# A change to a kernel

A Trainium2 kernel in raw Bass. Each change is traced through the code before it is run; then its result is given, and at the end why.

## The inputs

The reference program's inputs, by name, type and shape:

~~~text
dense_ctx: float32 [512, 16]
ids: int32 [512, 32]
tbl_0: float32 [1250, 32]
tbl_1: float32 [12500, 32]
tbl_2: float32 [1250, 32]
tbl_3: float32 [1000, 32]
tbl_4: float32 [125000, 32]
tbl_5: float32 [1000, 32]
tbl_6: float32 [12500, 32]
tbl_7: float32 [1250, 32]
tbl_8: float32 [12500, 32]
tbl_9: float32 [12500, 32]
tbl_10: float32 [1000, 32]
tbl_11: float32 [1250, 32]
tbl_12: float32 [125000, 32]
tbl_13: float32 [12500, 32]
tbl_14: float32 [125000, 32]
tbl_15: float32 [1000, 32]
tbl_16: float32 [125000, 32]
tbl_17: float32 [1250, 32]
tbl_18: float32 [12500, 32]
tbl_19: float32 [125000, 32]
tbl_20: float32 [125000, 32]
tbl_21: float32 [12500, 32]
tbl_22: float32 [1000, 32]
tbl_23: float32 [1250, 32]
tbl_24: float32 [125000, 32]
tbl_25: float32 [1250, 32]
tbl_26: float32 [1250, 32]
tbl_27: float32 [1250, 32]
tbl_28: float32 [1250, 32]
tbl_29: float32 [1000, 32]
tbl_30: float32 [1000, 32]
tbl_31: float32 [1000, 32]
W_top1: float32 [272, 512]
b_top1: float32 [512]
W_top2: float32 [512, 256]
b_top2: float32 [256]
W_top3: float32 [256, 1]
L0_rec_filter_0: float32 [1, 1024, 128]
L0_rec_filter_1: float32 [1, 4096, 128]
~~~

## The kernel

This version passes the check below.

~~~python
from contextlib import ExitStack
import concourse.bass as bass
from concourse import mybir
ALU = mybir.AluOpType
ACT = mybir.ActivationFunctionType
F32 = mybir.dt.float32
F32R = mybir.dt.float32r
I32 = mybir.dt.int32
P = 128
def cin_tower(nc, dense_ctx, ids, tables, W_top1, b_top1, W_top2, b_top2, W_top3,
              filter_0, filter_1, eye, fold_scale, out):
    B, D_CTX = dense_ctx.shape
    F = ids.shape[1]
    D = tables[0].shape[1]
    N = filter_0.shape[2]
    H1 = W_top1.shape[1]
    H2 = W_top2.shape[1]
    BT = B // P
    DC = 4
    C = DC * P
    CPB = D // DC
    CHUNKS = BT * CPB
    ROWS = F + 16
    KT = 4
    TILES = DC * CHUNKS
    HB = C // N
    DB = 4
    AB = F // HB - DB
    A_FIELD = HB * DB
    RD, RA = 4, 2
    PR = 3
    EARLY = 3 * F // 4
    SLOTS = 8
    assert (F, D, N, B % P) == (32, 32, 128, 0) and (DB, AB) == (4, 4)
    xt = nc.dram_tensor("xt_scratch", (CHUNKS, ROWS, C), F32).ap()
    w0_mm = nc.dram_tensor("w0_second_index_twice", (F, 2 * F, N), F32).ap()
    w0_hh = nc.dram_tensor("w0_first_index_twice", (2 * F, F, N), F32).ap()
    CH = ROWS * C
    with ExitStack() as ctx:
        def sb(name, shape, dt=F32):
            return ctx.enter_context(nc.sbuf_tensor(name, shape, dt))
        def psum(name, shape):
            return ctx.enter_context(nc.psum_tensor(name, shape, F32))
        def sem(name):
            return ctx.enter_context(nc.semaphore(name))
        acc0 = psum("acc0", [P, C])
        xm_ps = psum("xm_ps", [P, C])
        yd = psum("yd", [P, RD, C])
        ya = psum("ya", [P, RA, C])
        identity = sb("identity", [P, P])
        halves = sb("halves", [P, 1])
        idx = sb("idx", [P, BT, F], I32)
        emb = sb("emb", [P, 2, F * D])
        emb_sorted = sb("emb_sorted", [P, CPB, F * DC])
        xt_stage = sb("xt_stage", [P, CPB, P])
        xb = sb("xb", [P, KT, C])
        xm = sb("xm", [P, C])
        x16 = sb("x16", [3 * F, 2, C])
        whole = sb("whole", [P, 2, C])
        small = sb("small", [3 * F, C])
        small_split = sb("small_split", [3 * F, C], F32R)
        prev_hi = sb("prev_hi", [P, 3, C], F32R)
        prev_lo = sb("prev_lo", [P, 3, C], F32R)
        w1_hi = sb("w1_hi", [P, F, N], F32R)
        w1_lo = sb("w1_lo", [P, F, N], F32R)
        scaled = sb("scaled", [P, PR, AB * C])
        w1_raw = scaled[:].rearrange("p r c -> p (r c)")[:, 0:F * N].rearrange("p (h n) -> p h n", h=F)
        half = sb("half", [P, AB * C // 2])
        part = sb("part", [P, 2, DC, HB, N])
        acc = sb("acc", [P, 2, DC, HB, N])
        fold_a = sb("fold_a", [P, DC, 2, N])
        fold_b = sb("fold_b", [P, DC, N])
        w0 = sb("w0", [P, KT, N])
        w0_b = part[:, 0, 1].rearrange("p t n -> p (t n)").rearrange("p (t n) -> p t n", t=KT)
        w16 = part[0:3 * F, 0, 2, 0, :]
        w16_split = sb("w16_split", [3 * F, N], F32R)
        sum0 = sb("sum0", [P, C])
        sum1 = sb("sum1", [P, DC, N])
        half_sum = sb("half_sum", [P, 2, 2 * P])
        pooled0 = sb("pooled0", [P, BT, P])
        pooled1_b = sb("pooled1_b", [P, BT, P])
        pooled1 = sb("pooled1", [P, BT, P])
        ctx_in = sb("ctx_in", [P, BT, D_CTX])
        ctx_t = sb("ctx_t", [D_CTX, B])
        ctx_share = sb("ctx_share", [P, H1 // P, B])
        wt1_sb = sb("wt1_sb", [P, 2, H1])
        wt1_ctx = sb("wt1_ctx", [D_CTX, H1])
        wt2_sb = sb("wt2_sb", [P, H1 // P, H2])
        wt3_sb = sb("wt3_sb", [P, H2 // P])
        bt1_sb = sb("bt1_sb", [P, H1 // P])
        bt2_sb = sb("bt2_sb", [P, H2 // P])
        tower_ps = [yd[:, 0, :], yd[:, 1, :], yd[:, 2, :], yd[:, 3, :]]
        h1 = part[:, 0].rearrange("p q i n -> p q (i n)")
        h1_sum = part[:, 1].rearrange("p q i n -> p q (i n)")
        h2 = xb[:, 0:H2 // P, :]
        y = small[0:1, :]
        ids_loaded = sem("ids_loaded")
        later_ids_loaded = sem("later_ids_loaded")
        consts_loaded = sem("consts_loaded")
        w0_doubled = sem("w0_doubled")
        w0_loaded = sem("w0_loaded")
        w1_loaded = sem("w1_loaded")
        tower_loaded = sem("tower_loaded")
        w0_folded = sem("w0_folded")
        w_hi_ready = sem("w_hi_ready")
        w_lo_ready = sem("w_lo_ready")
        gathered_first = sem("gathered_first")
        gathered = [sem(f"gathered_{t}") for t in range(BT)]
        sorted_d = sem("sorted_d")
        xt_first_written = sem("xt_first_written")
        xt_written = sem("xt_written")
        xm_loaded = sem("xm_loaded")
        xb_loaded = sem("xb_loaded")
        x16_loaded = sem("x16_loaded")
        xm_in_psum = sem("xm_in_psum")
        product_ready = sem("product_ready")
        whole_used = sem("whole_used")
        small_ready = sem("small_ready")
        small_hi_ready = sem("small_hi_ready")
        small_lo_ready = sem("small_lo_ready")
        l0_done = sem("l0_done")
        prev_hi_ready = sem("prev_hi_ready")
        prev_lo_ready = sem("prev_lo_ready")
        summed0 = sem("summed0")
        a_ready = sem("a_ready")
        a_used = sem("a_used")
        d_ready = sem("d_ready")
        d_used = sem("d_used")
        halved = sem("halved")
        part_ready = sem("part_ready")
        fin_a = sem("fin_a")
        fin_b = sem("fin_b")
        summed1 = sem("summed1")
        folded0 = sem("folded0")
        folded1 = sem("folded1")
        pooled1_turned = sem("pooled1_turned")
        pooled1_ready = sem("pooled1_ready")
        ctx_turned = sem("ctx_turned")
        ctx_ready = sem("ctx_ready")
        ctx_mm = sem("ctx_mm")
        ctx_share_ready = sem("ctx_share_ready")
        tower_sum = sem("tower_sum")
        tower_mm = sem("tower_mm")
        tower_relu = sem("tower_relu")
        y_ready = sem("y_ready")
        y_written = sem("y_written")
        TURN_LEAD, TURN_SLOT = 2, 2
        def turns_before(c):
            return 2 * (1 + sum(1 for bt in range(1, BT) if bt * CPB - TURN_LEAD < c))
        def a_number(c, q, j):
            n = turns_before(c) + AB * (DC * c + q) + j
            if c + TURN_LEAD in [bt * CPB for bt in range(1, BT)] and 2 * q + j // 2 >= TURN_SLOT:
                n += 2
            return n
        def turn_number(bt):
            c = bt * CPB - TURN_LEAD
            return 0 if bt == 0 else turns_before(c) + AB * DC * c + 2 * TURN_SLOT
        def d_number(c, q, j):
            return DB * DC * c + 2 * DB * (q // 2) + 2 * j + q % 2
        def scale_of(c, q, h):
            at = h * D + DC * (c % CPB) + q
            return emb[:, (c // CPB) % 2, at:at + 1]
        def dram(tensor, offset, dims):
            return bass.AP(tensor.tensor, offset, dims)
        block = ctx.enter_context(nc.Block())
        @block.sync
        def _(sp):
            sp.dma_start(idx[:, 0, :], ids[0:P, :]).then_inc(ids_loaded, 16)
            sp.dma_start(identity[:], eye).then_inc(consts_loaded, 16)
            sp.dma_start(halves[:], fold_scale).then_inc(consts_loaded, 16)
            sp.dma_start(ctx_in[:], dense_ctx.rearrange("(t p) f -> p t f", p=P)).then_inc(consts_loaded, 16)
            sp.dma_start(idx[:, 1:BT, :], ids[P:B, :].rearrange("(t p) f -> p t f", p=P)).then_inc(later_ids_loaded, 16)
            for h in range(0, F, HB):
                sp.dma_start(w1_raw[:, h:h + HB, :], dram(filter_1, h * N * N, [[N, P], [N * N, HB], [1, N]])).then_inc(
                    w1_loaded, 16)
            def write_xt(bt, start, stop, done=xt_written):
                at = (bt * CPB + start) * CH
                piece = xt_stage[:, start:stop, :]
                sp.dma_start(dram(xt, at, [[P, P], [CH, stop - start], [1, P]]), piece).then_inc(done, 16)
                sp.dma_start(dram(xt, at + F * C, [[P, 64], [CH, stop - start], [1, P]]), piece[0:64]).then_inc(done, 16)
            def load_l0(c):
                at = c * CH
                if c > 0:
                    sp.wait_ge(xm_in_psum, c)
                sp.dma_start(xm[:], dram(xt, at, [[C, F], [0, 4], [1, C]])).then_inc(xm_loaded, 16)
                if c > 0:
                    sp.wait_ge(product_ready, KT * c)
                sp.dma_start(xb[:], dram(xt, at, [[C, F], [KT * C, 4], [1, KT * C]])).then_inc(xb_loaded, 16)
                if c > 0:
                    sp.wait_ge(small_ready, c)
                for s in range(2):
                    sp.dma_start(x16[:, s, :], dram(xt, at + 16 * C * s, [[0, 3], [C, F], [1, C]])).then_inc(
                        x16_loaded, 16)
            sp.wait_ge(a_used, 1)
            write_xt(0, 0, 2, xt_first_written)
            sp.wait_ge(xt_first_written, 32)
            load_l0(0)
            load_l0(1)
            sp.wait_ge(a_used, 2)
            write_xt(0, 2, 4)
            write_xt(0, 4, CPB)
            sp.wait_ge(xt_written, 64)
            for c in range(2, CHUNKS):
                bt = c // CPB
                if c % CPB == 0:
                    sp.wait_ge(a_used, turn_number(bt) + 2)
                    write_xt(bt, 0, 4)
                    write_xt(bt, 4, CPB)
                    sp.wait_ge(xt_written, 64 * (bt + 1))
                load_l0(c)
            sp.wait_ge(y_ready, 1)
            sp.dma_start(out.rearrange("b o -> o b"), y).then_inc(y_written, 16)
            sp.wait_ge(y_written, 16)
        @block.gpsimd
        def _(pool):
            def gather(bt, f, done):
                pool.indirect_dma_start(
                    emb[:, bt % 2, D * f:D * (f + 1)], None, tables[f],
                    bass.IndirectOffsetOnAxis(ap=idx[:, bt, f:f + 1], axis=0)).then_inc(done, 16)
            pool.wait_ge(ids_loaded, 16)
            for f in range(EARLY):
                gather(0, f, gathered_first)
            for f in range(EARLY, F):
                gather(0, f, gathered[0])
            pool.wait_ge(later_ids_loaded, 16)
            for f in range(16):
                gather(1, f, gathered[1])
            def sum_tile(c, q):
                n = DC * c + q
                pool.wait_ge(a_used, a_number(c, q, AB - 1) + 1)
                if n > 0:
                    pool.wait_ge(part_ready, n)
                piece = scaled[:, n % PR, :]
                pool.tensor_tensor(half[:], piece[:, 0:AB * C // 2], piece[:, AB * C // 2:AB * C], ALU.add).then_inc(halved, 1)
                if c > 1:
                    pool.wait_ge(d_used, d_number(c - 2, q, 0) + 1)
                pool.wait_ge(halved, n + 1)
                pool.tensor_tensor(part[:, c % 2, q].rearrange("p i n -> p (i n)"), half[:, 0:C], half[:, C:2 * C],
                                   ALU.add).then_inc(part_ready, 1)
            def fold0(bt):
                pool.wait_ge(summed0, CPB * (bt + 1))
                pool.tensor_tensor(half_sum[:, 0, :], sum0[:, 0:2 * P], sum0[:, 2 * P:C], ALU.add).then_inc(folded0, 1)
                pool.wait_ge(folded0, 2 * bt + 1)
                pool.tensor_tensor(pooled0[:, bt, :], half_sum[:, 0, 0:P], half_sum[:, 0, P:2 * P], ALU.add).then_inc(folded0, 1)
            def fold1(bt):
                pool.wait_ge(summed1, CPB * (bt + 1))
                pool.tensor_tensor(half_sum[:, 1, :].rearrange("p (q n) -> p q n", q=2), sum1[:, 0:2, :], sum1[:, 2:4, :],
                                   ALU.add).then_inc(folded1, 1)
                pool.wait_ge(folded1, 2 * bt + 1)
                pool.tensor_tensor(pooled1_b[:, bt, :], half_sum[:, 1, 0:P], half_sum[:, 1, P:2 * P], ALU.add).then_inc(folded1, 1)
            def small_product(c):
                pool.wait_ge(x16_loaded, 32 * (c + 1))
                if c > 0:
                    pool.wait_ge(small_lo_ready, c)
                pool.tensor_tensor(small[:], x16[:, 0, :], x16[:, 1, :], ALU.mult).then_inc(small_ready, 1)
            def gathers_of(c):
                if c < 4:
                    return [(1, f) for f in range(16 + 4 * c, 20 + 4 * c)]
                bt, k = (c - 1) // CPB + 1, (c - 1) % CPB
                if bt < 2 or bt >= BT or k >= 5:
                    return []
                return [(bt, f) for f in range(F * k // 5, F * (k + 1) // 5)]
            small_product(0)
            for c in range(CHUNKS):
                some = gathers_of(c)
                for q in range(DC):
                    sum_tile(c, q)
                    for bt, f in some[len(some) * q // DC:len(some) * (q + 1) // DC]:
                        if f == 0 and bt >= 2:
                            pool.wait_ge(d_used, DB * DC * CPB * (bt - 1))
                        gather(bt, f, gathered[bt])
                    if q == 0 and c + 1 < CHUNKS:
                        small_product(c + 1)
                    if q == 1 and c % CPB == CPB - 1:
                        fold0(c // CPB)
                    if q == 2 and c % CPB == 2 and c > 2:
                        fold1(c // CPB - 1)
            fold1(BT - 1)
        @block.scalar
        def _(act):
            for r in range(2):
                act.dma_start(dram(w0_mm, r * F * N, [[2 * F * N, F], [1, F * N]]),
                              dram(filter_0, 0, [[F * N, F], [1, F * N]])).then_inc(w0_doubled, 16)
                act.dma_start(dram(w0_hh, r * F * F * N, [[F * N, F], [1, F * N]]),
                              dram(filter_0, 0, [[F * N, F], [1, F * N]])).then_inc(w0_doubled, 16)
            act.wait_ge(w0_doubled, 64)
            act.dma_start(w0[:], dram(w0_mm, 0, [[(2 * F + 1) * N, F], [KT * N, 4], [1, KT * N]])).then_inc(
                w0_loaded, 16)
            for t in range(KT):
                act.dma_start(w0_b[:, t, :], dram(w0_hh, t * F * N, [[(F + 1) * N, F], [KT * F * N, 4], [1, N]])
                              ).then_inc(w0_loaded, 16)
            for r in range(3):
                act.dma_start(w16[F * r:F * (r + 1)], dram(w0_mm, 16 * N, [[(2 * F + 1) * N, F], [1, N]])).then_inc(
                    w0_loaded, 16)
            act.dma_start(wt1_sb[:], W_top1[0:2 * P, :].rearrange("(t p) n -> p t n", p=P)).then_inc(tower_loaded, 16)
            act.dma_start(wt1_ctx[:], W_top1[2 * N:2 * N + D_CTX, :]).then_inc(tower_loaded, 16)
            act.dma_start(wt2_sb[:], W_top2.rearrange("(t p) n -> p t n", p=P)).then_inc(tower_loaded, 16)
            with nc.allow_non_contiguous_dma(reason="a few hundred words, once"):
                act.dma_start(wt3_sb[:], W_top3.rearrange("(t p) n -> p (t n)", p=P)).then_inc(tower_loaded, 16)
                act.dma_start(bt1_sb[:], b_top1.rearrange("(t p) -> p t", p=P)).then_inc(tower_loaded, 16)
                act.dma_start(bt2_sb[:], b_top2.rearrange("(t p) -> p t", p=P)).then_inc(tower_loaded, 16)
            act.wait_ge(w0_loaded, 16 * (KT + 4))
            act.activation(w16_split[:], w16, ACT.Copy).then_inc(w_hi_ready, 1)
            act.wait_ge(ctx_turned, 1)
            act.activation(ctx_t[:], acc0[0:D_CTX, :], ACT.Copy).then_inc(ctx_ready, 1)
            act.wait_ge(w1_loaded, 16 * (F // HB))
            for s in range(2):
                act.activation(w1_hi[:, s * F // 2:(s + 1) * F // 2, :], w1_raw[:, s * F // 2:(s + 1) * F // 2, :],
                               ACT.Copy).then_inc(w_hi_ready, 1)
            def copy_ctx_share(q):
                act.wait_ge(ctx_mm, q + 1)
                act.activation(ctx_share[:, q, :], yd[:, q % 2, :], ACT.Identity,
                               bias=bt1_sb[:, q:q + 1]).then_inc(ctx_share_ready, 1)
            act.wait_ge(tower_loaded, 16 * 6)
            for q in range(H1 // P):
                copy_ctx_share(q)
            def sort_d(bt, fields):
                act.activation(emb_sorted[:, :, DC * fields.start:DC * fields.stop].rearrange("b g (h d) -> b g h d", d=DC),
                               emb[:, bt % 2, D * fields.start:D * fields.stop].rearrange("b (h g d) -> b g h d", g=CPB, d=DC),
                               ACT.Copy).then_inc(sorted_d, 1)
            def stage_xt(bt, half_of):
                n = turn_number(bt) + half_of
                act.wait_ge(a_ready, n + 1)
                if bt > 0 and half_of == 0:
                    act.wait_ge(xt_written, 64 * bt)
                act.activation(xt_stage[:, 4 * half_of:4 * half_of + 4, :], ya[:, n % RA, :], ACT.Copy).then_inc(a_used, 1)
            def copy_xm(c):
                act.wait_ge(xm_loaded, 16 * (c + 1))
                if c > 0:
                    act.wait_ge(product_ready, KT * c)
                act.activation(xm_ps[:], xm[:], ACT.Copy).then_inc(xm_in_psum, 1)
            def small_high(c):
                act.wait_ge(small_ready, c + 1)
                if c > 0:
                    act.wait_ge(l0_done, c)
                act.activation(small_split[:], small[:], ACT.Copy).then_inc(small_hi_ready, 1)
            def prev_high(c):
                act.wait_ge(l0_done, c + 1)
                if c > 2:
                    act.wait_ge(d_ready, DB * DC * (c - 2))
                act.activation(prev_hi[:, c % 3, :], acc0[:], ACT.Relu).then_inc(prev_hi_ready, 1)
            def scale_bank(c, q, j):
                n, tile = a_number(c, q, j), DC * c + q
                act.wait_ge(a_ready, n + 1)
                if j == 0 and tile >= PR:
                    act.wait_ge(halved, tile - PR + 1)
                for i in range(HB):
                    op = act.activation(scaled[:, tile % PR, C * j + N * i:C * j + N * (i + 1)],
                                        ya[:, n % RA, N * i:N * (i + 1)], ACT.Copy,
                                        scale=scale_of(c, q, A_FIELD + HB * j + i))
                op.then_inc(a_used, 1)
            act.wait_ge(gathered_first, 16 * EARLY)
            sort_d(0, slice(0, EARLY))
            act.wait_ge(gathered[0], 16 * (F - EARLY))
            sort_d(0, slice(EARLY, F))
            stage_xt(0, 0)
            stage_xt(0, 1)
            copy_xm(0)
            small_high(0)
            prev_high(0)
            copy_xm(1)
            for c in range(CHUNKS):
                turning = c + TURN_LEAD in [bt * CPB for bt in range(1, BT)]
                for s in range(SLOTS):
                    if turning and s == TURN_SLOT:
                        stage_xt((c + TURN_LEAD) // CPB, 0)
                        stage_xt((c + TURN_LEAD) // CPB, 1)
                    for j in (2 * (s % 2), 2 * (s % 2) + 1):
                        scale_bank(c, s // 2, j)
                        if j % 2 == 0 and c + 1 < CHUNKS:
                            if s == KT:
                                small_high(c + 1)
                            if s == 6:
                                prev_high(c + 1)
                    if s == 5 and c + 2 < CHUNKS:
                        copy_xm(c + 2)
                    if turning and s == 0:
                        bt = (c + TURN_LEAD) // CPB
                        act.wait_ge(gathered[bt], 16 * F)
                        sort_d(bt, slice(0, F))
            act.wait_ge(pooled1_turned, 1)
            act.activation(pooled1[:], acc0[:].rearrange("p (t b) -> p t b", t=BT), ACT.Copy).then_inc(pooled1_ready, 1)
            for q in range(H1 // P):
                act.wait_ge(tower_sum, q + 1)
                act.activation(h1[:, q, :], h1_sum[:, q, :], ACT.Relu).then_inc(tower_relu, 1)
            act.wait_ge(tower_mm, H1 // P + H2 // P)
            for q in range(H2 // P):
                act.activation(h2[:, q, :], ya[:, q, :], ACT.Relu,
                               bias=bt2_sb[:, q:q + 1]).then_inc(tower_relu, 1)
            act.wait_ge(tower_mm, H1 // P + H2 // P + 1)
            act.activation(y, acc0[0:1, :], ACT.Copy).then_inc(y_ready, 1)
        @block.vector
        def _(dve):
            dve.wait_ge(consts_loaded, 48)
            dve.wait_ge(w0_loaded, 16 * (4 + KT))
            dve.tensor_tensor(w0[:], w0[:], w0_b, ALU.add).then_inc(w0_folded, 1)
            dve.wait_ge(w0_folded, 1)
            dve.tensor_scalar(w0[:, 0, :], w0[:, 0, :], halves[:, 0:1], None, ALU.mult).then_inc(w0_folded, 1)
            dve.wait_ge(w_hi_ready, 1)
            low_third = w16_split[2 * F:3 * F]
            dve.tensor_tensor(low_third, w16[2 * F:3 * F], low_third.bitcast(F32), ALU.subtract).then_inc(w_lo_ready, 1)
            for s in range(2):
                dve.wait_ge(w_hi_ready, 2 + s)
                fields = slice(s * F // 2, (s + 1) * F // 2)
                dve.tensor_tensor(w1_lo[:, fields, :], w1_raw[:, fields, :], w1_hi[:, fields, :].bitcast(F32),
                                  ALU.subtract).then_inc(w_lo_ready, 1)
            def product(c, k):
                n = KT * c + k
                if k == 0:
                    dve.wait_ge(xm_in_psum, c + 1)
                    dve.wait_ge(xb_loaded, 16 * (c + 1))
                if n > 1:
                    dve.wait_ge(whole_used, n - 1)
                dve.tensor_tensor(whole[:, n % 2, :], xb[:, k, :], xm_ps[:], ALU.mult).then_inc(product_ready, 1)
            def small_low(c):
                dve.wait_ge(small_hi_ready, c + 1)
                middle = small_split[F:2 * F]
                dve.tensor_tensor(middle, small[F:2 * F], middle.bitcast(F32), ALU.subtract).then_inc(small_lo_ready, 1)
            def prev_low(c):
                dve.wait_ge(prev_hi_ready, c + 1)
                dve.scalar_tensor_tensor(prev_lo[:, c % 3, :], acc0[:], 0.0, prev_hi[:, c % 3, :].bitcast(F32),
                                         ALU.max, ALU.subtract).then_inc(prev_lo_ready, 1)
            def add_to_sum0(c):
                bt = c // CPB
                if c % CPB == 0:
                    if bt > 0:
                        dve.wait_ge(folded0, 2 * bt - 1)
                    dve.tensor_scalar(sum0[:], acc0[:], 0.0, None, ALU.max).then_inc(summed0, 1)
                else:
                    dve.wait_ge(summed0, c)
                    dve.scalar_tensor_tensor(sum0[:], acc0[:], 0.0, sum0[:], ALU.max, ALU.add).then_inc(summed0, 1)
            def add_bank(c, q, j):
                n = d_number(c, q, j)
                dve.wait_ge(d_ready, n + 1)
                if j == 0:
                    dve.wait_ge(part_ready, DC * c + q + 1)
                    if c > 1:
                        dve.wait_ge(fin_a, c - 1)
                else:
                    dve.wait_ge(d_used, n - 1)
                for i in range(HB):
                    before = part[:, c % 2, q, i, :] if j == 0 else acc[:, c % 2, q, i, :]
                    op = dve.scalar_tensor_tensor(acc[:, c % 2, q, i, :], yd[:, n % RD, N * i:N * (i + 1)],
                                                  scale_of(c, q, HB * j + i), before, ALU.mult, ALU.add)
                op.then_inc(d_used, 1)
            def finish_a(c):
                dve.wait_ge(d_used, DB * DC * (c + 1))
                if c > 0:
                    dve.wait_ge(fin_b, c)
                dve.tensor_tensor(fold_a[:], acc[:, c % 2, :, 0:2, :], acc[:, c % 2, :, 2:4, :], ALU.add).then_inc(fin_a, 1)
            def finish_b(c):
                dve.wait_ge(fin_a, c + 1)
                if c > 0:
                    dve.wait_ge(summed1, c)
                dve.tensor_tensor(fold_b[:], fold_a[:, :, 0, :], fold_a[:, :, 1, :], ALU.add).then_inc(fin_b, 1)
            def finish_c(c):
                bt = c // CPB
                dve.wait_ge(fin_b, c + 1)
                if c % CPB == 0:
                    if bt > 0:
                        dve.wait_ge(folded1, 2 * bt - 1)
                    dve.tensor_scalar(sum1[:], fold_b[:], 0.0, None, ALU.max).then_inc(summed1, 1)
                else:
                    dve.wait_ge(summed1, c)
                    dve.scalar_tensor_tensor(sum1[:], fold_b[:], 0.0, sum1[:], ALU.max, ALU.add).then_inc(summed1, 1)
            for k in range(KT):
                product(0, k)
            small_low(0)
            prev_low(0)
            add_to_sum0(0)
            for c in range(CHUNKS + 1):
                for s in range(SLOTS):
                    pair, j = s // 4, s % 4
                    if c > 0:
                        add_bank(c - 1, 2 * pair, j)
                    if c + 1 < CHUNKS:
                        if s < KT:
                            product(c + 1, s)
                        if s == KT:
                            small_low(c + 1)
                    if c > 0:
                        add_bank(c - 1, 2 * pair + 1, j)
                    if s == 5 and c > 1:
                        finish_a(c - 2)
                    if s == 6:
                        if c + 1 < CHUNKS:
                            prev_low(c + 1)
                            add_to_sum0(c + 1)
                    if s == 7 and c > 1:
                        finish_b(c - 2)
                        finish_c(c - 2)
            finish_a(CHUNKS - 1)
            finish_b(CHUNKS - 1)
            finish_c(CHUNKS - 1)
            dve.wait_ge(ctx_share_ready, H1 // P)
            for q in range(H1 // P):
                dve.wait_ge(tower_mm, q + 1)
                dve.tensor_tensor(h1_sum[:, q, :], tower_ps[q], ctx_share[:, q, :], ALU.add).then_inc(tower_sum, 1)
        @block.tensor
        def _(pe):
            pe.wait_ge(consts_loaded, 48)
            for t in range(BT):
                turn = pe.transpose(acc0[0:D_CTX, P * t:P * (t + 1)], ctx_in[:, t, :], identity[:])
            turn.then_inc(ctx_turned, 1)
            pe.wait_ge(ctx_ready, 1)
            pe.wait_ge(tower_loaded, 16 * 6)
            for q in range(H1 // P):
                if q > 1:
                    pe.wait_ge(ctx_share_ready, q - 1)
                pe.matmul(yd[:, q % 2, :], wt1_ctx[:, P * q:P * (q + 1)], ctx_t[:], start=True,
                          stop=True).then_inc(ctx_mm, 1)
            def three_passes(dst, v_hi, v_lo, m_hi, m_lo, start, stop):
                pe.matmul(dst, v_hi, m_hi, start=start, stop=False)
                pe.matmul(dst, v_hi, m_lo, start=False, stop=False)
                return pe.matmul(dst, v_lo, m_hi, start=False, stop=stop)
            def turn_x(bt, half_of):
                n = turn_number(bt) + half_of
                if n >= RA:
                    pe.wait_ge(a_used, n - RA + 1)
                for q in range(4):
                    turn = pe.transpose(ya[:, n % RA, P * q:P * (q + 1)], emb_sorted[:, 4 * half_of + q, :], identity[:])
                turn.then_inc(a_ready, 1)
            def layer0(c, k):
                n = KT * c + k
                if k == 0 and c > 0:
                    pe.wait_ge(prev_hi_ready, c)
                    pe.wait_ge(summed0, c)
                pe.wait_ge(product_ready, n + 1)
                pe.matmul(acc0[:], w0[:, k, :], whole[:, n % 2, :], start=k == 0, stop=False).then_inc(whole_used, 1)
            def layer0_rest(c):
                pe.wait_ge(small_lo_ready, c + 1)
                pe.matmul(acc0[:], w16_split[:], small_split[:], start=False, stop=True).then_inc(l0_done, 1)
            def bank_a(c, q, j):
                n, fields = a_number(c, q, j), slice(A_FIELD + HB * j, A_FIELD + HB * (j + 1))
                pe.wait_ge(a_used, n - RA + 1)
                three_passes(ya[:, n % RA, :], prev_hi[:, c % 3, P * q:P * (q + 1)], prev_lo[:, c % 3, P * q:P * (q + 1)],
                             w1_hi[:, fields, :], w1_lo[:, fields, :], True, True).then_inc(a_ready, 1)
            def bank_d(c, q, j):
                n, fields = d_number(c, q, j), slice(HB * j, HB * (j + 1))
                if n >= RD:
                    pe.wait_ge(d_used, n - RD + 1)
                three_passes(yd[:, n % RD, :], prev_hi[:, c % 3, P * q:P * (q + 1)], prev_lo[:, c % 3, P * q:P * (q + 1)],
                             w1_hi[:, fields, :], w1_lo[:, fields, :], True, True).then_inc(d_ready, 1)
            pe.wait_ge(sorted_d, 2)
            turn_x(0, 0)
            turn_x(0, 1)
            pe.wait_ge(w0_folded, 2)
            pe.wait_ge(w_lo_ready, 1)
            for k in range(KT):
                layer0(0, k)
            layer0_rest(0)
            pe.wait_ge(w_lo_ready, 3)
            pe.wait_ge(ctx_share_ready, H1 // P)
            for c in range(CHUNKS + 1):
                turning = c + TURN_LEAD in [bt * CPB for bt in range(1, BT)]
                if c < CHUNKS:
                    pe.wait_ge(prev_hi_ready, c + 1)
                    pe.wait_ge(prev_lo_ready, c + 1)
                for s in range(SLOTS):
                    if turning and s == TURN_SLOT:
                        bt = (c + TURN_LEAD) // CPB
                        pe.wait_ge(sorted_d, 2 + bt)
                        turn_x(bt, 0)
                        turn_x(bt, 1)
                    for j in (2 * (s % 2), 2 * (s % 2) + 1):
                        if c > 0:
                            bank_d(c - 1, 2 * (s // 4) + j % 2, s % 4)
                        if c < CHUNKS:
                            bank_a(c, s // 2, j)
                    if c + 1 < CHUNKS:
                        if 2 <= s < 2 + KT:
                            layer0(c + 1, s - 2)
                        if s == 1 + KT:
                            layer0_rest(c + 1)
            pe.wait_ge(folded1, 2 * BT)
            for t in range(BT):
                turn = pe.transpose(acc0[:, P * t:P * (t + 1)], pooled1_b[:, t, :], identity[:])
            turn.then_inc(pooled1_turned, 1)
            pe.wait_ge(folded0, 2 * BT)
            pe.wait_ge(d_used, DB * DC * CHUNKS)
            for q in range(H1 // P):
                pe.matmul(tower_ps[q], wt1_sb[:, 0, P * q:P * (q + 1)], pooled0[:], start=True, stop=False)
            pe.wait_ge(pooled1_ready, 1)
            for q in range(H1 // P):
                pe.matmul(tower_ps[q], wt1_sb[:, 1, P * q:P * (q + 1)], pooled1[:],
                          start=False, stop=True).then_inc(tower_mm, 1)
            for t in range(H1 // P):
                pe.wait_ge(tower_relu, t + 1)
                for q in range(H2 // P):
                    mm = pe.matmul(ya[:, q, :], wt2_sb[:, t, P * q:P * (q + 1)], h1[:, t, :],
                                   start=t == 0, stop=t == H1 // P - 1)
                    if t == H1 // P - 1:
                        mm.then_inc(tower_mm, 1)
            for t in range(H2 // P):
                pe.wait_ge(tower_relu, H1 // P + t + 1)
                mm = pe.matmul(acc0[0:1, :], wt3_sb[:, t:t + 1], h2[:, t, :], start=t == 0, stop=t == H2 // P - 1)
            mm.then_inc(tower_mm, 1)
def kernel(**inputs):
    import numpy as np
    import concourse.bacc as bacc
    from concourse.bass_utils import run_bass_kernel_spmd
    nc = bacc.Bacc("TRN2", target_bir_lowering=False, num_devices=1)
    arrays = {}
    def given(name, a):
        arrays[f"in_{name}"] = np.ascontiguousarray(a)
        a = arrays[f"in_{name}"]
        return nc.dram_tensor(f"in_{name}", a.shape, mybir.dt.from_np(a.dtype), kind="ExternalInput").ap()
    n_fields = inputs["ids"].shape[1]
    scale = np.ones((P, 1), np.float32)
    scale[::4] = 0.5
    args = [given("dense_ctx", inputs["dense_ctx"]), given("ids", inputs["ids"]),
            [given(f"tbl_{f}", inputs[f"tbl_{f}"]) for f in range(n_fields)]]
    args += [given(n, inputs[n]) for n in ("W_top1", "b_top1", "W_top2", "b_top2", "W_top3",
                                           "L0_rec_filter_0", "L0_rec_filter_1")]
    args += [given("eye", np.eye(P, dtype=np.float32)), given("fold_scale", scale)]
    y = nc.dram_tensor("y", (inputs["ids"].shape[0], 1), F32, kind="ExternalOutput").ap()
    cin_tower(nc, *args, y)
    r = run_bass_kernel_spmd(nc, [arrays], core_ids=[0])
    return r.results[0]["y"]
~~~

## The check

Each version is built for the chip and then run in the instruction-level simulator with its race detector on. The run must end, and the outputs must be finite and agree with the reference within bounds. A version can fail by a data race, a semaphore race, a deadlock, NaN or inf, wrong values, a read of memory that it has not written, or a refusal by the build. The simulator fills memory that was never written with NaN and refuses most reads of bytes that still belong to an earlier tile. The race detector takes semaphore waits and drains, with what follows from them, as order. Queue order serves between TensorE's matmuls and transposes, except in the row-tile case below; on another engine it does not order a compute instruction's write after an earlier compute instruction's read, whatever the distance. It also counts as data races, when nothing orders them, two engines on one PSUM bank and 32-partition quadrant, reads included; two matmuls from different row tiles of one tiling mode into one bank and quadrant; and two Pool instructions in which different Q7 cores both read or both write the same 16 partitions, the cores being counted from each operand's start partition. A wait on an engine's compute instruction covers its earlier compute instructions. Most reads of SBUF or PSUM bytes last written under another tensor's name are refused, padding included.

## Change 1, to the kernel above

~~~diff
--- before.py
+++ after.py
@@ -30,8 +30,10 @@
     RD, RA = 4, 2
     PR = 3
     EARLY = 3 * F // 4
+    EARLY_NEXT = 20
+    GATHER_CHUNKS = 20
     SLOTS = 8
-    assert (F, D, N, B % P) == (32, 32, 128, 0) and (DB, AB) == (4, 4)
+    assert (F, D, N, B % P) == (32, 32, 128, 0) and (DB, AB, RD) == (4, 4, 4)
     xt = nc.dram_tensor("xt_scratch", (CHUNKS, ROWS, C), F32).ap()
     w0_mm = nc.dram_tensor("w0_second_index_twice", (F, 2 * F, N), F32).ap()
     w0_hh = nc.dram_tensor("w0_first_index_twice", (2 * F, F, N), F32).ap()
@@ -50,7 +52,7 @@
         identity = sb("identity", [P, P])
         halves = sb("halves", [P, 1])
         idx = sb("idx", [P, BT, F], I32)
-        emb = sb("emb", [P, 2, F * D])
+        emb = sb("emb", [P, BT, F * D])
         emb_sorted = sb("emb_sorted", [P, CPB, F * DC])
         xt_stage = sb("xt_stage", [P, CPB, P])
         xb = sb("xb", [P, KT, C])
@@ -67,16 +69,14 @@
         w1_raw = scaled[:].rearrange("p r c -> p (r c)")[:, 0:F * N].rearrange("p (h n) -> p h n", h=F)
         half = sb("half", [P, AB * C // 2])
         part = sb("part", [P, 2, DC, HB, N])
-        acc = sb("acc", [P, 2, DC, HB, N])
-        fold_a = sb("fold_a", [P, DC, 2, N])
-        fold_b = sb("fold_b", [P, DC, N])
+        acc = sb("acc", [P, 2, N])
         w0 = sb("w0", [P, KT, N])
         w0_b = part[:, 0, 1].rearrange("p t n -> p (t n)").rearrange("p (t n) -> p t n", t=KT)
         w16 = part[0:3 * F, 0, 2, 0, :]
         w16_split = sb("w16_split", [3 * F, N], F32R)
         sum0 = sb("sum0", [P, C])
-        sum1 = sb("sum1", [P, DC, N])
-        half_sum = sb("half_sum", [P, 2, 2 * P])
+        sum1 = sb("sum1", [P, BT, 2, N])
+        half_sum = sb("half_sum", [P, 2 * P])
         pooled0 = sb("pooled0", [P, BT, P])
         pooled1_b = sb("pooled1_b", [P, BT, P])
         pooled1 = sb("pooled1", [P, BT, P])
@@ -125,11 +125,9 @@
         a_ready = sem("a_ready")
         a_used = sem("a_used")
         d_ready = sem("d_ready")
-        d_used = sem("d_used")
         halved = sem("halved")
         part_ready = sem("part_ready")
-        fin_a = sem("fin_a")
-        fin_b = sem("fin_b")
+        chained = sem("chained")
         summed1 = sem("summed1")
         folded0 = sem("folded0")
         folded1 = sem("folded1")
@@ -155,11 +153,14 @@
         def turn_number(bt):
             c = bt * CPB - TURN_LEAD
             return 0 if bt == 0 else turns_before(c) + AB * DC * c + 2 * TURN_SLOT
+        PAIR_STEPS = 2 * HB * DB + HB - 1
         def d_number(c, q, j):
             return DB * DC * c + 2 * DB * (q // 2) + 2 * j + q % 2
+        def chain_count(pair, j, i, t):
+            return PAIR_STEPS * pair + 2 * (HB * j + i) + t + 1
         def scale_of(c, q, h):
             at = h * D + DC * (c % CPB) + q
-            return emb[:, (c // CPB) % 2, at:at + 1]
+            return emb[:, c // CPB, at:at + 1]
         def dram(tensor, offset, dims):
             return bass.AP(tensor.tensor, offset, dims)
         block = ctx.enter_context(nc.Block())
@@ -215,7 +216,7 @@
         def _(pool):
             def gather(bt, f, done):
                 pool.indirect_dma_start(
-                    emb[:, bt % 2, D * f:D * (f + 1)], None, tables[f],
+                    emb[:, bt, D * f:D * (f + 1)], None, tables[f],
                     bass.IndirectOffsetOnAxis(ap=idx[:, bt, f:f + 1], axis=0)).then_inc(done, 16)
             pool.wait_ge(ids_loaded, 16)
             for f in range(EARLY):
@@ -223,7 +224,7 @@
             for f in range(EARLY, F):
                 gather(0, f, gathered[0])
             pool.wait_ge(later_ids_loaded, 16)
-            for f in range(16):
+            for f in range(EARLY_NEXT):
                 gather(1, f, gathered[1])
             def sum_tile(c, q):
                 n = DC * c + q
@@ -233,49 +234,40 @@
                 piece = scaled[:, n % PR, :]
                 pool.tensor_tensor(half[:], piece[:, 0:AB * C // 2], piece[:, AB * C // 2:AB * C], ALU.add).then_inc(halved, 1)
                 if c > 1:
-                    pool.wait_ge(d_used, d_number(c - 2, q, 0) + 1)
+                    pool.wait_ge(chained, PAIR_STEPS * (2 * (c - 2) + q // 2 + 1))
                 pool.wait_ge(halved, n + 1)
                 pool.tensor_tensor(part[:, c % 2, q].rearrange("p i n -> p (i n)"), half[:, 0:C], half[:, C:2 * C],
                                    ALU.add).then_inc(part_ready, 1)
             def fold0(bt):
                 pool.wait_ge(summed0, CPB * (bt + 1))
-                pool.tensor_tensor(half_sum[:, 0, :], sum0[:, 0:2 * P], sum0[:, 2 * P:C], ALU.add).then_inc(folded0, 1)
+                pool.tensor_tensor(half_sum[:], sum0[:, 0:2 * P], sum0[:, 2 * P:C], ALU.add).then_inc(folded0, 1)
                 pool.wait_ge(folded0, 2 * bt + 1)
-                pool.tensor_tensor(pooled0[:, bt, :], half_sum[:, 0, 0:P], half_sum[:, 0, P:2 * P], ALU.add).then_inc(folded0, 1)
-            def fold1(bt):
-                pool.wait_ge(summed1, CPB * (bt + 1))
-                pool.tensor_tensor(half_sum[:, 1, :].rearrange("p (q n) -> p q n", q=2), sum1[:, 0:2, :], sum1[:, 2:4, :],
-                                   ALU.add).then_inc(folded1, 1)
-                pool.wait_ge(folded1, 2 * bt + 1)
-                pool.tensor_tensor(pooled1_b[:, bt, :], half_sum[:, 1, 0:P], half_sum[:, 1, P:2 * P], ALU.add).then_inc(folded1, 1)
+                pool.tensor_tensor(pooled0[:, bt, :], half_sum[:, 0:P], half_sum[:, P:2 * P], ALU.add).then_inc(folded0, 1)
             def small_product(c):
                 pool.wait_ge(x16_loaded, 32 * (c + 1))
                 if c > 0:
                     pool.wait_ge(small_lo_ready, c)
                 pool.tensor_tensor(small[:], x16[:, 0, :], x16[:, 1, :], ALU.mult).then_inc(small_ready, 1)
-            def gathers_of(c):
-                if c < 4:
-                    return [(1, f) for f in range(16 + 4 * c, 20 + 4 * c)]
-                bt, k = (c - 1) // CPB + 1, (c - 1) % CPB
-                if bt < 2 or bt >= BT or k >= 5:
-                    return []
-                return [(bt, f) for f in range(F * k // 5, F * (k + 1) // 5)]
+            def small_low(c):
+                pool.wait_ge(small_hi_ready, c + 1)
+                middle = small_split[F:2 * F]
+                pool.tensor_tensor(middle, small[F:2 * F], middle.bitcast(F32), ALU.subtract).then_inc(small_lo_ready, 1)
+            later = [(bt, f) for bt in range(1, BT) for f in range(F)][EARLY_NEXT:]
+            per_tile = [len(later) * k // (DC * GATHER_CHUNKS) for k in range(DC * GATHER_CHUNKS + 1)]
             small_product(0)
+            small_low(0)
             for c in range(CHUNKS):
-                some = gathers_of(c)
+                if c + 1 < CHUNKS:
+                    small_product(c + 1)
                 for q in range(DC):
                     sum_tile(c, q)
-                    for bt, f in some[len(some) * q // DC:len(some) * (q + 1) // DC]:
-                        if f == 0 and bt >= 2:
-                            pool.wait_ge(d_used, DB * DC * CPB * (bt - 1))
-                        gather(bt, f, gathered[bt])
+                    if c < GATHER_CHUNKS:
+                        for bt, f in later[per_tile[DC * c + q]:per_tile[DC * c + q + 1]]:
+                            gather(bt, f, gathered[bt])
                     if q == 0 and c + 1 < CHUNKS:
-                        small_product(c + 1)
+                        small_low(c + 1)
                     if q == 1 and c % CPB == CPB - 1:
                         fold0(c // CPB)
-                    if q == 2 and c % CPB == 2 and c > 2:
-                        fold1(c // CPB - 1)
-            fold1(BT - 1)
         @block.scalar
         def _(act):
             for r in range(2):
@@ -316,7 +308,7 @@
                 copy_ctx_share(q)
             def sort_d(bt, fields):
                 act.activation(emb_sorted[:, :, DC * fields.start:DC * fields.stop].rearrange("b g (h d) -> b g h d", d=DC),
-                               emb[:, bt % 2, D * fields.start:D * fields.stop].rearrange("b (h g d) -> b g h d", g=CPB, d=DC),
+                               emb[:, bt, D * fields.start:D * fields.stop].rearrange("b (h g d) -> b g h d", g=CPB, d=DC),
                                ACT.Copy).then_inc(sorted_d, 1)
             def stage_xt(bt, half_of):
                 n = turn_number(bt) + half_of
@@ -368,7 +360,7 @@
                     for j in (2 * (s % 2), 2 * (s % 2) + 1):
                         scale_bank(c, s // 2, j)
                         if j % 2 == 0 and c + 1 < CHUNKS:
-                            if s == KT:
+                            if s == 2:
                                 small_high(c + 1)
                             if s == 6:
                                 prev_high(c + 1)
@@ -412,10 +404,6 @@
                 if n > 1:
                     dve.wait_ge(whole_used, n - 1)
                 dve.tensor_tensor(whole[:, n % 2, :], xb[:, k, :], xm_ps[:], ALU.mult).then_inc(product_ready, 1)
-            def small_low(c):
-                dve.wait_ge(small_hi_ready, c + 1)
-                middle = small_split[F:2 * F]
-                dve.tensor_tensor(middle, small[F:2 * F], middle.bitcast(F32), ALU.subtract).then_inc(small_lo_ready, 1)
             def prev_low(c):
                 dve.wait_ge(prev_hi_ready, c + 1)
                 dve.scalar_tensor_tensor(prev_lo[:, c % 3, :], acc0[:], 0.0, prev_hi[:, c % 3, :].bitcast(F32),
@@ -429,69 +417,54 @@
                 else:
                     dve.wait_ge(summed0, c)
                     dve.scalar_tensor_tensor(sum0[:], acc0[:], 0.0, sum0[:], ALU.max, ALU.add).then_inc(summed0, 1)
-            def add_bank(c, q, j):
-                n = d_number(c, q, j)
-                dve.wait_ge(d_ready, n + 1)
+            def add_banks(c, pair, j):
+                g = 2 * c + pair
+                n = d_number(c, 2 * pair, j)
+                dve.wait_ge(d_ready, n + 2)
                 if j == 0:
-                    dve.wait_ge(part_ready, DC * c + q + 1)
-                    if c > 1:
-                        dve.wait_ge(fin_a, c - 1)
+                    dve.wait_ge(part_ready, DC * c + 2 * pair + 2)
+                for i in range(HB):
+                    for t in range(2):
+                        q, slot = 2 * pair + t, (n + t) % RD
+                        y_part = yd[:, slot, N * i:N * (i + 1)]
+                        before = part[:, c % 2, q, 0, :] if i == j == 0 else acc[:, t, :]
+                        after = y_part if (j, i) == (DB - 1, HB - 1) else acc[:, t, :]
+                        if (i, j) != (0, 0):
+                            dve.wait_ge(chained, chain_count(g, j, i, t) - 2)
+                        elif g > 0:
+                            dve.wait_ge(chained, PAIR_STEPS * g)
+                        dve.scalar_tensor_tensor(after, y_part, scale_of(c, q, HB * j + i), before,
+                                                 ALU.mult, ALU.add).then_inc(chained, 1)
+            def finish_pair(c, pair):
+                g, bt = 2 * c + pair, c // CPB
+                slot = d_number(c, 2 * pair, DB - 1) % RD
+                total = yd[:, slot:slot + 2, N * (HB - 1):N * HB]
+                for k in range(1, HB):
+                    dve.wait_ge(chained, PAIR_STEPS * (g + 1) - HB + k)
+                    dve.tensor_tensor(total, total, part[:, c % 2, 2 * pair:2 * pair + 2, k, :], ALU.add).then_inc(chained, 1)
+                dve.wait_ge(chained, PAIR_STEPS * (g + 1))
+                if g % (2 * CPB) == 0:
+                    dve.tensor_scalar(sum1[:, bt], total, 0.0, None, ALU.max).then_inc(summed1, 1)
                 else:
-                    dve.wait_ge(d_used, n - 1)
-                for i in range(HB):
-                    before = part[:, c % 2, q, i, :] if j == 0 else acc[:, c % 2, q, i, :]
-                    op = dve.scalar_tensor_tensor(acc[:, c % 2, q, i, :], yd[:, n % RD, N * i:N * (i + 1)],
-                                                  scale_of(c, q, HB * j + i), before, ALU.mult, ALU.add)
-                op.then_inc(d_used, 1)
-            def finish_a(c):
-                dve.wait_ge(d_used, DB * DC * (c + 1))
-                if c > 0:
-                    dve.wait_ge(fin_b, c)
-                dve.tensor_tensor(fold_a[:], acc[:, c % 2, :, 0:2, :], acc[:, c % 2, :, 2:4, :], ALU.add).then_inc(fin_a, 1)
-            def finish_b(c):
-                dve.wait_ge(fin_a, c + 1)
-                if c > 0:
-                    dve.wait_ge(summed1, c)
-                dve.tensor_tensor(fold_b[:], fold_a[:, :, 0, :], fold_a[:, :, 1, :], ALU.add).then_inc(fin_b, 1)
-            def finish_c(c):
-                bt = c // CPB
-                dve.wait_ge(fin_b, c + 1)
-                if c % CPB == 0:
-                    if bt > 0:
-                        dve.wait_ge(folded1, 2 * bt - 1)
-                    dve.tensor_scalar(sum1[:], fold_b[:], 0.0, None, ALU.max).then_inc(summed1, 1)
-                else:
-                    dve.wait_ge(summed1, c)
-                    dve.scalar_tensor_tensor(sum1[:], fold_b[:], 0.0, sum1[:], ALU.max, ALU.add).then_inc(summed1, 1)
+                    dve.wait_ge(summed1, g)
+                    dve.scalar_tensor_tensor(sum1[:, bt], total, 0.0, sum1[:, bt], ALU.max, ALU.add).then_inc(summed1, 1)
             for k in range(KT):
                 product(0, k)
-            small_low(0)
             prev_low(0)
             add_to_sum0(0)
             for c in range(CHUNKS + 1):
                 for s in range(SLOTS):
-                    pair, j = s // 4, s % 4
                     if c > 0:
-                        add_bank(c - 1, 2 * pair, j)
-                    if c + 1 < CHUNKS:
-                        if s < KT:
-                            product(c + 1, s)
-                        if s == KT:
-                            small_low(c + 1)
-                    if c > 0:
-                        add_bank(c - 1, 2 * pair + 1, j)
-                    if s == 5 and c > 1:
-                        finish_a(c - 2)
-                    if s == 6:
-                        if c + 1 < CHUNKS:
-                            prev_low(c + 1)
-                            add_to_sum0(c + 1)
-                    if s == 7 and c > 1:
-                        finish_b(c - 2)
-                        finish_c(c - 2)
-            finish_a(CHUNKS - 1)
-            finish_b(CHUNKS - 1)
-            finish_c(CHUNKS - 1)
+                        add_banks(c - 1, s // 4, s % 4)
+                    if c + 1 < CHUNKS and s < KT:
+                        product(c + 1, s)
+                    if c > 0 and s % 4 == 3:
+                        finish_pair(c - 1, s // 4)
+                    if s == 6 and c + 1 < CHUNKS:
+                        prev_low(c + 1)
+                        add_to_sum0(c + 1)
+            dve.wait_ge(summed1, 2 * CHUNKS)
+            dve.tensor_tensor(pooled1_b[:], sum1[:, :, 0, :], sum1[:, :, 1, :], ALU.add).then_inc(folded1, 1)
             dve.wait_ge(ctx_share_ready, H1 // P)
             for q in range(H1 // P):
                 dve.wait_ge(tower_mm, q + 1)
@@ -537,8 +510,13 @@
                              w1_hi[:, fields, :], w1_lo[:, fields, :], True, True).then_inc(a_ready, 1)
             def bank_d(c, q, j):
                 n, fields = d_number(c, q, j), slice(HB * j, HB * (j + 1))
-                if n >= RD:
-                    pe.wait_ge(d_used, n - RD + 1)
+                g, t = 2 * c + q // 2, q % 2
+                if j >= 2:
+                    pe.wait_ge(chained, chain_count(g, j - 2, HB - 1, t))
+                elif g > 0 and j == 0:
+                    pe.wait_ge(chained, chain_count(g - 1, DB - 2, HB - 1, t))
+                elif g > 0:
+                    pe.wait_ge(summed1, g)
                 three_passes(yd[:, n % RD, :], prev_hi[:, c % 3, P * q:P * (q + 1)], prev_lo[:, c % 3, P * q:P * (q + 1)],
                              w1_hi[:, fields, :], w1_lo[:, fields, :], True, True).then_inc(d_ready, 1)
             pe.wait_ge(sorted_d, 2)
@@ -572,12 +550,11 @@
                             layer0(c + 1, s - 2)
                         if s == 1 + KT:
                             layer0_rest(c + 1)
-            pe.wait_ge(folded1, 2 * BT)
+            pe.wait_ge(folded1, 1)
             for t in range(BT):
                 turn = pe.transpose(acc0[:, P * t:P * (t + 1)], pooled1_b[:, t, :], identity[:])
             turn.then_inc(pooled1_turned, 1)
             pe.wait_ge(folded0, 2 * BT)
-            pe.wait_ge(d_used, DB * DC * CHUNKS)
             for q in range(H1 // P):
                 pe.matmul(tower_ps[q], wt1_sb[:, 0, P * q:P * (q + 1)], pooled0[:], start=True, stop=False)
             pe.wait_ge(pooled1_ready, 1)
~~~

### Trace

1. The hunks in order.
 - Constants: `EARLY_NEXT = 20`, `GATHER_CHUNKS = 20`; the assert adds RD = 4.
 - Buffers: `emb` holds BT batches. `acc` shrinks to [P, 2, N]; `fold_a` and `fold_b` go. `sum1` becomes [P, BT, 2, N] and `half_sum` [P, 2P].
 - Semaphores: `d_used`, `fin_a`, `fin_b` go; `chained` comes, with `PAIR_STEPS` and `chain_count`.
 - Pool: gathers are respread, the `part` wait moves to `chained`, `fold1` goes, `small_product` moves earlier, and `small_low` arrives from VectorE.
 - ScalarE: `small_high` moves from slot 4 to slot 2.
 - VectorE: `add_banks` and `finish_pair` replace `add_bank` and the three finishes; one fold writes `pooled1_b`.
 - TensorE: `bank_d` waits on `chained`/`summed1`; the tail waits `folded1 >= 1`.

2. Space and shapes. `acc0` viewed with t=BT gives BT = 4, so CPB = 8 and CHUNKS = 32. Growth per partition is 8 KiB for `emb` and 2 KiB for `sum1`; `acc` gives back 15 KiB, the folds 6 KiB and `half_sum` 1 KiB. The total falls.

3. Does `chained` count as its formula says? `PAIR_STEPS` = 32 + 3 = 35. `add_banks` increments once per (i, t): 8 per j, 32 per pair; `finish_pair` adds 3. For g = 0, j = 0 the values are 1..8; (j=1, i=0, t=0) waits `chain_count - 2` = 7, the last op of t = 0. The first op of pair g waits 35g, so `acc` is rewritten only after its last read. In `finish_pair` the waits are 35g + 32, 33, 34, then 35(g+1). Only VectorE increments it. The chain is consistent, ending at 64 × 35 = 2240.

4. Are the PSUM banks of `yd` safe? `d_number` gives slots 0,1 for even j and 2,3 for odd j. TensorE at j = 2, t waits `chain_count(g, 0, 3, t)`, the last use of slot t. At j = 3 it waits the same for j = 1. For the next pair, j = 0 waits `chain_count(g - 1, 2, 3, t)`, and j = 1 waits `summed1 >= g`, which follows every access to `total` in slots 2,3. While t = 1's last op runs, TensorE may write only the t = 0 bank. At g = 0, `ctx_share_ready` covers the earlier ScalarE reads. No conflict here.

5. Are the VectorE operands legal? Each op has one PSUM input (`y_part` or `total`) and one SBUF input, with fp32 output to PSUM. `total` spans two banks through a later dim; the Trainium skill's SBUF page describes such a step as landing in the next bank of the same partition. Accepted.

6. Are the values right? For each t, `acc` starts from `part[..., 0, :]`, adds 16 scaled fields, and then adds `part` k = 1..3; ReLU follows per (chunk, q). That is the old sum in another order. `sum1[:, bt]` is set at g = 0, 16, 32, 48 and added to elsewhere; the final add over t yields [P, 4, 128]. The result agrees apart from rounding.

7. Is `part` overwritten early? Pool at (c, q) waits 35(2(c-2) + q//2 + 1), which includes that pair's three `part` adds. At the tail, `h1_sum` overwrites `part[:, 1]` after VectorE waited `summed1 >= 64`. The removed TensorE `d_used` wait is replaced by `folded1 >= 1`, itself after `summed1 >= 64`; the tower matmuls into `yd` come later on that queue. Closed.

8. Gathers: `later` has 96 - 20 = 76 entries over 80 tiles. Batch 2 ends near tile 47 (chunk 11), before its sort at chunk 14; batch 3 ends by chunk 19, before chunk 22. Batch slots are no longer reused, so the removed `d_used` wait has nothing left to guard.

9. Deadlock? For chunk c, Pool's `small_low(c+1)` follows `sum_tile(c, 0)` and waits for ScalarE's slot 2. That needs `small_product(c+1)`, issued on Pool before `sum_tile(c, 0)`, and `l0_done >= c+1`, from the preceding iteration. TensorE needs `small_lo_ready` at slot 5 only. TensorE at slot 5 also needs `summed1` from VectorE's slot 3, whose `product(c+1, 3)` needs layer-0 matmuls of TensorE's slots 2 and 3. No cycle.

10. `small_low` on Pool: what are its neighbours? The op is `pool.tensor_tensor(middle, small[F:2 * F], middle.bitcast(F32), ALU.subtract)`, with every operand on partitions 32..63. Counted from the operand's start partition, core 0 takes 32..47 and core 1 takes 48..63. Every other Pool `tensor_tensor` starts at partition 0, so there core 2 takes 32..47 and core 3 takes 48..63. The check counts different cores writing, or reading, the same 16 partitions in two unordered Pool instructions. The Trainium skill's GPSIMD page says consecutive Pool instructions are not a barrier between the cores, so queue order does not help. Which pairs have a wait?

11. First pair: `small_product(0)` then `small_low(0)`. The latter waits `small_hi_ready >= 1`, set after ScalarE waited `small_ready >= 1`; ordered. `small_product(1)` then waits `small_lo_ready >= 1`; ordered too.

12. Next, in chunk 0: `sum_tile(0, 0)` ends with the `part` add (128 partitions, `part_ready` = 1), and `small_low(1)` follows, waiting only `small_hi_ready >= 2`. That increment follows `small_ready >= 2`, from `small_product(1)` before the tile, plus `l0_done >= 1` and earlier ScalarE work. ScalarE by slot 2 has waited for no `halved` (tiles 0 and 1 are below PR = 3) and never waits for `part_ready`. So core 2 may still write 32..47 of `part` while core 0 writes 32..47 of `small_split`. Nothing orders them.

13. The other side: `sum_tile(0, 1)` waits `a_used` for bank (0, 1, 3), from ScalarE's slot 3, and `part_ready >= 1`. Neither implies `small_lo_ready >= 2`: TensorE consumes that at slot 5. So the `half` add is also unordered with `small_low(1)`, sharing partitions 32..63 for reads and writes with the cores shifted by two. A middle trip, c = 10, has the same pattern: ScalarE's `halved` waits concern only older tiles, and `small_low(11)` is awaited by neither neighbour. For c = 31 no `small_low` is issued.

14. Ranking: `chained`, the PSUM slots, `part` reuse, gathers and tail all close. The remaining fault is the unordered partition-32 Pool op among partition-0 Pool ops, met first in chunk 0 between the `part` add of tile 0 and `small_low(1)`. It rests on missing waits, so it recurs in every chunk up to 30. The forecast is a data race.

Verdict before the run: it fails with a data race (chance of passing: 12 in 100).

### Result

The version failed with a data race.

~~~text
RaceCondition: Serialization hazard (Pool instruction with Q7 core 2 reading SBUF partitions 32-47 then Pool instruction with Q7 core 0 reading SBUF partitions 32-47): the earlier instruction completes at semaphore $112 >= 320 and engine Pool has only waited for $112 >= 0 when the current instruction issues; two Q7 cores both reading, or both writing, the same 16 SBUF partitions at the same time can corrupt data and hang the Pool engine (seen on trn2 hardware). Make the Pool engine wait for the earlier instruction's completion before it issues the current one.
Earlier instruction:
I-476 :  PL DMACopy out=[dt.float32@emb_set+1632:[[4096, 128], [1, 32]]] in=[dt.float32@in_tbl_19_set:[[32, 125000], [1, 32]], dt.int32@idx_set+51:[[128, 128], [1, 1]], R[Pool_last_index_474]] queue=qPoolDynamic mode=Copy oob_is_err=True cce_op=AluOpType.bypass single_packet=False ant_dge_precooked=False  update:S[gathered_1]+=16
Current instruction:
I-480 :  PL TensorTensor wait:S[small_hi_ready]>=1 out=[dt.float32r@small_split_set+16384:[[512, 32], [1, 512]]] in=[dt.float32@small_set+16384:[[512, 32], [1, 512]], dt.float32@small_split_set+16384:[[512, 32], [1, 512]]] op=AluOpType.subtract  update:S[small_lo_ready]++1
~~~

## Trying a fix

Step 10 found it. I-480 is `small_low(0)`, with core 0 on partitions 32-47; I-476 is `gather(1, 19)`, the twentieth on `gathered_1` (16 x 20 = 320), with core 2 reading `idx` there. Starting `small_low` at partition 0 aligns all pairs.

~~~diff
--- before.py
+++ after.py
@@ -251,6 +251,6 @@
             def small_low(c):
                 pool.wait_ge(small_hi_ready, c + 1)
-                middle = small_split[F:2 * F]
-                pool.tensor_tensor(middle, small[F:2 * F], middle.bitcast(F32), ALU.subtract).then_inc(small_lo_ready, 1)
+                first = small_split[0:F]
+                pool.tensor_tensor(first, small[0:F], first.bitcast(F32), ALU.subtract).then_inc(small_lo_ready, 1)
             later = [(bt, f) for bt in range(1, BT) for f in range(F)][EARLY_NEXT:]
             per_tile = [len(later) * k // (DC * GATHER_CHUNKS) for k in range(DC * GATHER_CHUNKS + 1)]
~~~

All Pool operands now start at partition 0, so each core keeps its own 16 partitions. The thirds of `small` are equal, and `w16_split` holds high, high, low: rows ordered low, high, high give the same three products. No count or space changes. The risk is a second fault in the `chained` counts or the PSUM banks that this early stop hid; recounting them finds none, so a pass is likely. Chance of passing: 83 in 100.

The patched version passed the check.

The passing run confirms the realigned operands and shows no second fault in the simulator; the patched version was not run on a chip. The patch cures the fault: each Q7 core has the same partitions in `small_low` as in the other Pool instructions. It adds no wait and gives up nothing of the change, since the subtract stays on Pool. The printed Pool code shows no other operand off partition 0.

## Why change 1 failed

The deciding rule, that two cores must not both read or both write the same 16 partitions at once, is the message's; the Trainium skill's GPSIMD page adds that consecutive Pool instructions are no barrier between cores. Before the change the subtract ran on VectorE, so no Pool instruction counted its cores from partition 32. The hazard is real on trn2: by the message it can corrupt data and hang the Pool engine.

The trace in hindsight. The forecast was right, and step 10 decided it. That step compared only "Every other Pool `tensor_tensor`" and left out the gathers, which also read `idx` on Pool. Step 11 therefore ordered `small_low(0)` against `small_product` alone.

Step 14 is false: "met first in chunk 0 between the `part` add of tile 0 and `small_low(1)`". The reported pair comes before the chunk loop. Its claim that the gathers close is false too, since one of them is in the reported pair: step 8 checked only their timing and their slots in `emb`, not their reads of `idx` by the Q7 cores.

Step 4 is false where it says that "TensorE may write only the t = 0 bank". At j = 1 `bank_d` waits only for `summed1`, so slots 2 and 3 may be written while the last operation of j = 0 runs. Those are other banks, so its conclusion stands.

Step 5 is false in "Each op has one PSUM input" and "one SBUF input, with fp32 output to PSUM". Most steps of `add_banks` write `acc` in SBUF, the ReLU writes `sum1` in SBUF, and the last fold has two SBUF inputs. Its conclusion that the operands are legal is not affected.

The pairs of steps 12 and 13 are likely real by their missing waits, but no run reached them. The patched version starts `small_low` at partition 0, so they are gone there too. Its pass supports the closures of `chained`, `yd`, `part` and deadlock in the simulator.

To carry over. When an operation on a partition slice moves to Pool, compare its start partition with those of all Pool instructions that may still be running, indirect gathers and their index reads included, and find the wait that orders each pair in which different cores both read, or both write, the same 16 partitions.
